# A change to a kernel

A Trainium2 kernel in raw Bass. Each change is traced through the code before it is run; then its result is given, and at the end why.

## The inputs

The reference program's inputs, by name, type and shape:

~~~text
x: float32 [16, 512, 128]
adj: float32 [16, 512, 512]
nodemask: float32 [16, 512]
L0_gnn_weight: float32 [256, 128]
L0_gnn_bias: float32 [128]
L1_gnn_weight: float32 [5, 128, 128]
L1_gnn_w_ih: float32 [384, 128]
L1_gnn_w_hh: float32 [384, 128]
L1_gnn_b_ih: float32 [384]
L1_gnn_b_hh: float32 [384]
~~~

## The kernel

This version passes the check below. Parts that the changes do not touch are left out, as marked.

~~~python
from contextlib import ExitStack
import concourse.bass as bass
from concourse import mybir
ALU = mybir.AluOpType
ACT = mybir.ActivationFunctionType
F32 = mybir.dt.float32
F32R = mybir.dt.float32r
P = 128
LAYERS = 5
LN_EPS = 1e-5
ROW_EPS = 1e-8
UNITS = ((0, 0), (1, 2), (2, 4), (0, 1), (1, 3))
# ... lines 13 to 31 left out
        unit is not None and unit[1] in layers
# ... lines 33 to 36 left out
class Window:
    def __init__(self, batches, first, trip=None):
        self.batches, self.first, self.trip = batches, first, trip
# ... lines 40 to 69 left out
        after = (self, slot + 1) if slot + 1 < SLOTS else (Window(self.batches, self.first + 1, self.trip), 0)
# ... lines 71 to 76 left out
    def prepares(self):
        return -1 <= self.first < self.batches - 1
    def finishes(self):
        return 3 <= self.first < self.batches + 3
    def ramps(self):
        return self.first < 2
# ... lines 83 to 89 stand in the diff
        return self.value(lambda n: count(self.batches, n, slot, layers))
    def carried(self, slot):
        return self.units(slot, range(LAYERS - 1))
    def turned(self, slot):
        return self.units(slot, range(1, LAYERS))
    def until_made(self, slot, layers=range(LAYERS)):
# ... lines 96 to 100 left out
    def prepared(self, each, k):
        return self.value(lambda n: each * (n + 1) + k)
# ... lines 103 to 113 left out
def program(nc, x, xt, adj, adjt, mask, w0, b0, wlt, wiht, whht, gru_b, out):
    B, N, D = x.shape
    C = N // P
    G = 3
    assert D == P and N == 512 and wlt.shape[0] == LAYERS and B >= 6
    with ExitStack() as ctx:
        def sb(name, shape, dtype=F32):
            return ctx.enter_context(nc.sbuf_tensor(name, shape, dtype))
        def bank(name):
            return ctx.enter_context(nc.psum_tensor(name, [P, 512], F32))
        def sem(name):
            return ctx.enter_context(nc.semaphore(name))
        ident = sb("ident", [P, P])
        zeros = sb("zeros", [P, P])
        minus_half = sb("minus_half", [P, C])
        first_sigmoid = sb("first_sigmoid", [P, C])
        mask_cols = sb("mask_cols", [P, B * C])
        bias0 = sb("bias0", [P, D])
        gru_bias = sb("gru_bias", [P, 2 * G])
        bih_cols, bhh_cols = gru_bias[:, 0:G], gru_bias[:, G:2 * G]
        rz_bias = sb("rz_bias", [P, 2])
        w0_in = sb("w0_in", [P, 2 * D])
        w0_hi = sb("w0_hi", [P, 2 * D], F32R)
        w0_lo = sb("w0_lo", [P, 2 * D], F32R)
        wih_t = sb("wih_t", [P, G * D])
        whh_t = sb("whh_t", [P, G * D])
        wl_t = sb("wl_t", [P, LAYERS, D])
        whh_hi = sb("whh_hi", [P, G * D], F32R)
        whh_lo = sb("whh_lo", [P, G * D], F32R)
        wc_hi = sb("wc_hi", [P, LAYERS, G * D], F32R)
# ... lines 144 to 152 stand in the diff
        h_hi = [sb(f"h_hi{i}", [P, N], F32R) for i in range(LAYERS)]
        h_lo = [sb(f"h_lo{i}", [P, N], F32R) for i in range(LAYERS)]
        adjt_hi = sb("adjt_hi", [P, C, N], F32R)
        adjt_lo = sb("adjt_lo", [P, C, N], F32R)
        xt_hi = sb("xt_hi", [P, N], F32R)
        xt_lo = sb("xt_lo", [P, N], F32R)
        y_hi = sb("y_hi", [P, C, D], F32R)
        y_lo = sb("y_lo", [P, C, D], F32R)
        own = sb("own", [P, C, D])
        sum_of = sb("sum_of", [P, C, N])
        mean_t = sb("mean_t", [P, N])
        row_sum = sb("row_sum", [P, C])
        row_eps = sb("row_eps", [P, C])
        row_inv = sb("row_inv", [P, C])
        pre1 = sb("pre1", [P, C, D])
        stats1 = sb("stats1", [P, C, 6])
        mv1 = sb("mv1", [P, C, 2])
        var1 = sb("var1", [P, C])
        rstd1 = sb("rstd1", [P, C])
        x1 = sb("x1", [P, C, D])
        tok_hi = sb("tok_hi", [P, N], F32R)
        tok_lo = sb("tok_lo", [P, N], F32R)
# ... lines 175 to 185 left out
        cent2 = sb("cent2", [P, C, D])
        y_out = sb("y_out", [P, C, D])
        ps_tok = bank("ps_tok")
        ps_hn, ps_r, ps_z, ps_in = bank("ps_hn"), bank("ps_r"), bank("ps_z"), bank("ps_in")
        ps_b = [bank(f"ps_b{i}") for i in range(3)]
# ... lines 191 to 196 stand in the diff
        s_xt_in = sem("s_xt_in")
# ... lines 198 to 204 stand in the diff
        s_xt_hi = sem("s_xt_hi")
        s_xt_lo = sem("s_xt_lo")
        s_adjt_hi = sem("s_adjt_hi")
        s_adjt_lo = sem("s_adjt_lo")
        s_row_sum = sem("s_row_sum")
        s_rinv = sem("s_rinv")
        s_xw = sem("s_xw")
        s_y_hi = sem("s_y_hi")
        s_own = sem("s_own")
        s_nsum = sem("s_nsum")
        s_nsum_out = sem("s_nsum_out")
        s_nsum_tok = sem("s_nsum_tok")
        s_mixed = sem("s_mixed")
        s_pre1 = sem("s_pre1")
        s_stats1 = sem("s_stats1")
        s_mv1 = sem("s_mv1")
        s_var1 = sem("s_var1")
        s_rstd1 = sem("s_rstd1")
        s_x1 = sem("s_x1")
        s_x1_kept = sem("s_x1_kept")
        s_x1_hi = sem("s_x1_hi")
        s_x1_lo = sem("s_x1_lo")
        s_x1t = sem("s_x1t")
        s_h0 = sem("s_h0")
        s_h0_hi = sem("s_h0_hi")
        s_h0_lo = sem("s_h0_lo")
        s_edges = sem("s_edges")
# ... lines 232 to 234 left out
        s_agg = sem("s_agg")
# ... lines 236 to 254 left out
        s_var2 = sem("s_var2")
        s_rstd2 = sem("s_rstd2")
        s_cent2 = sem("s_cent2")
        s_out = sem("s_out")
# ... lines 259 to 271 stand in the diff
            def load_xt(b):
                sp.dma_start(xt_in[:], xt[b]).then_inc(s_xt_in, 16)
            def load_adjt(b):
                sp.dma_start(adjt_in[:], adjt[b].rearrange("(c p) m -> p c m", p=P)).then_inc(s_adjt_in, 16)
            def load_x(b):
                sp.dma_start(x_in[:], x[b].rearrange("(c p) d -> p c d", p=P)).then_inc(s_x_in, 16)
# ... lines 278 to 295 stand in the diff
                    y = x1 if w.first == B + 2 else y_out
                    sp.dma_start(out[w.batch(3)].rearrange("(c p) d -> p c d", p=P), y[:]).then_inc(s_stored, 16)
                if w.loads():
# ... lines 299 to 308 stand in the diff
            for n in range(B - 2, B + 3):
                window(Window(B, n))
            sp.wait_ge(s_stored, 16 * (B + 1))
        @block.gpsimd
        def _(pool):
            pool.sem_inc(s_cent2, 1)
            nc.gpsimd.memset(zeros[:], 0.0).then_inc(s_const, 1)
            nc.gpsimd.memset(minus_half[:], -0.5).then_inc(s_const, 1)
            pool.wait_ge(s_const, 2)
            nc.gpsimd.affine_select(out=ident[:], in_=zeros[:], compare_op=ALU.not_equal, fill=1.0, base=0,
                                    pattern=[[-1, P]], channel_multiplier=1).then_inc(s_const, 1)
# ... lines 320 to 327 stand in the diff
                def rstd1_of_batch():
                    pool.wait_ge(s_var1, w.prepared(1, 1))
                    nc.gpsimd.tensor_tensor(rstd1[:], var1[:], minus_half[:], ALU.pow).then_inc(s_rstd1, 1)
                def last_norm():
                    var, rstd = (var1, rstd1) if w.first == B + 2 else (var2, rstd2)
# ... lines 333 to 345 left out
                for slot in range(SLOTS):
# ... lines 347 to 368 left out
                    if slot == 4 and w.prepares() and not w.ramps():
                        pool.wait_ge(s_h0_hi, w.prepared(1, 1))
                        nc.gpsimd.tensor_tensor(h_lo[0][:], h[0][:], raw(h_hi[0][:]),
                                                ALU.subtract).then_inc(s_h0_lo, 1)
                    if w.unit(slot):
                        pool.wait_ge(s_z, w.units(slot + 1))
# ... lines 375 to 415 stand in the diff
                def h0_of_batch():
                    act.wait_ge(s_x1t, w.prepared(1, 1))
                    evacuate(h[0][:], ps_b[1][:]).then_inc(s_h0, 1)
                def h0_hi_of_batch():
                    act.wait_ge(s_h0, w.prepared(1, 1))
# ... lines 421 to 423 left out
                for slot in range(SLOTS):
                    made = w.unit_before(slot)[1] + 1 if w.unit_before(slot) else None
# ... lines 426 to 431 left out
                    if w.unit(slot):
                        act.wait_ge(s_agg, w.units(slot + 1))
                        evacuate(agg_hi[:], ps_tok[:]).then_inc(s_agg_hi, 1)
                    if w.prepares():
                        if slot == 0 and w.makes_parts():
# ... lines 437 to 458 stand in the diff
                                     x1[:].rearrange("p c d -> p (c d)")).then_inc(s_x1_kept, 1)
                    if w.next_turned(slot):
                        v, s = w.next_turned(slot)
                        act.wait_ge(s_tok, v.turned(s + 1))
                        evacuate(tok_hi[:], ps_tok[:]).then_inc(s_tok_hi, 1)
                    if w.unit_before(slot) and made < LAYERS:
                        act.wait_ge(s_h, w.units(slot))
# ... lines 466 to 488 stand in the diff
                    if w.prepares() and slot == 4:
                        if w.ramps():
                            h0_of_batch()
                        h0_hi_of_batch()
                    if w.unit(slot):
                        act.wait_ge(s_z_sum, w.units(slot + 1))
                        if w.first > 0 or slot > 0:
                            act.wait_ge(s_h, w.units(slot))
                        nc.scalar.activation(z_gate[:], ps_z[:], ACT.Sigmoid, bias=rz_bias[:, 1:2]).then_inc(s_z, 1)
                    if w.prepares():
                        if slot == 0 and w.first >= 1:
# ... lines 500 to 571 stand in the diff
                    if w.first < B + 2:
                        dve.wait_ge(s_cent2, w.freed())
                    b = w.batch(3)
                    for c in range(C):
                        last = nc.vector.scalar_tensor_tensor(
# ... lines 577 to 604 left out
                for slot in range(SLOTS):
# ... lines 606 to 609 left out
                    if slot == 0 and 0 <= w.first < 3:
                        dve.wait_ge(s_h0_hi, w.young(1, 1))
                        low_part(h_lo[0][:], h[0][:], h_hi[0][:]).then_inc(s_h0_lo, 1)
                    if w.prepares():
                        if slot == 0 and w.makes_parts():
                            xt_lo_of_batch()
# ... lines 616 to 642 stand in the diff
                    if w.unit_before(slot):
                        dve.wait_ge(s_n, w.units(slot))
                        nc.vector.scalar_tensor_tensor(out=ps_in[:], in0=z_gate[:], scalar=1.0, in1=ps_in[:],
                                                       op0=ALU.subtract, op1=ALU.mult).then_inc(s_zm1n, 1)
                    if w.unit(slot):
                        dve.wait_ge(s_agg_hi, w.units(slot + 1))
                        low_part(agg_lo[:], ps_tok[:], agg_hi[:]).then_inc(s_agg_lo, 1)
# ... lines 650 to 661 stand in the diff
                    if w.unit_before(slot):
# ... lines 663 to 684 stand in the diff
                        moments2()
                        if w.first == B + 2:
                            v = Window(B, B + 1)
                            dve.wait_ge(s_stored, v.freed(16))
# ... lines 689 to 698 left out
                    if w.prepares():
                        if slot == 0 and w.makes_parts():
                            xw_parts(0)
                        if slot == 1:
                            dve.wait_ge(s_rinv, w.prepared(2, 1))
                            nc.vector.reciprocal(row_inv[:], row_eps[:]).then_inc(s_rinv, 1)
                            if not w.ramps():
                                if w.first >= 3:
# ... lines 707 to 721 stand in the diff
            def turn(dst, src):
                return nc.tensor.transpose(dst, src, ident[:])
            def split_product(dst, lhs_hi, lhs_lo, rhs_hi, rhs_lo, start, stop):
# ... lines 725 to 764 stand in the diff
                ring = [pe.snap(w.batch(back) % RING) if w.first - back >= 0 else None for back in range(3)]
                def edges_from(c, back):
                    return edges[:, bass.ds(ring[back], 1), c, :].rearrange("p o m -> p (o m)")
                def state_products(slot):
                    layer = w.unit(slot)[1]
# ... lines 770 to 776 stand in the diff
                    own = w.home(slot)
                    if w.first > 0 or slot > 0:
                        pe.wait_ge(s_rhn, w.units(slot))
                    gate(ps_hn, 2, h_hi[own], h_lo[own], whh_hi, whh_lo, True, True)
# ... lines 781 to 784 left out
                def last_state():
# ... lines 786 to 788 left out
                    for c in range(C):
                        last = turn(ps_b[1][:, c * P:(c + 1) * P], h[LAYERS][:, c * P:(c + 1) * P])
                    last.then_inc(s_last, 1)
                for slot in range(SLOTS):
                    unit = w.unit(slot)
                    layer = w.unit(slot)[1] if w.unit(slot) else None
# ... lines 795 to 801 stand in the diff
                            pe.wait_ge(s_tok_lo, w.turned(slot + 1))
                        for c in range(C):
                            nc.tensor.matmul(ps_tok[:], tok_hi[:, c * P:(c + 1) * P], edges_from(c, unit[0]),
                                             start=c == 0, stop=False)
                        if layer == 0:
                            pe.wait_ge(s_x1_lo, w.young(1, 1))
                        for c in range(C):
# ... lines 809 to 824 stand in the diff
                        state_products(slot)
                    if slot == 1 and w.idles():
                        last_state()
                    if w.prepares() and slot == 4 and not w.ramps():
# ... lines 829 to 831 left out
                    if w.next_turned(slot):
# ... lines 833 to 835 left out
                        for c in range(C):
                            last = turn(ps_tok[:, c * P:(c + 1) * P], h[t][:, c * P:(c + 1) * P])
                        last.then_inc(s_tok, 1)
# ... lines 839 to 852 stand in the diff
                        gate(ps_z, 1, agg_hi, agg_lo, wi_hi, wi_lo, False, True).then_inc(s_z_sum, 1)
                        if w.first > 0 or slot > 0:
                            pe.wait_ge(s_h, w.units(slot))
                        gate(ps_in, 2, agg_hi, agg_lo, wi_hi, wi_lo, True, True).then_inc(s_in_sum, 1)
# ... lines 857 to 868 stand in the diff
    import numpy as _np
    import concourse.bacc as _bacc
    from concourse import mybir as _mybir
    from concourse.bass_utils import run_bass_kernel_spmd as _run
    x, adj, nodemask = _np.asarray(x), _np.asarray(adj), _np.asarray(nodemask)
# ... lines 874 to 896 left out
~~~

## The check

Each version is built for the chip and then run in the instruction-level simulator with its race detector on. The run must end, and the outputs must be finite and agree with the reference within bounds. A version can fail by a data race, a semaphore race, a deadlock, NaN or inf, wrong values, a read of memory that it has not written, or a refusal by the build. The simulator fills memory that was never written with NaN and refuses most reads of bytes that still belong to an earlier tile.

## Change 1, to the kernel above

~~~diff
--- before.py
+++ after.py
@@ -83,7 +83,7 @@
     def leads(self):
         return self.first < 1
     def makes_parts(self):
-        return self.prepares() and self.first != 0
+        return self.prepares() and self.first > 0
     def loads(self):
         return -1 <= self.first < self.batches - 2
     def units(self, slot, layers=range(LAYERS)):
@@ -144,9 +144,12 @@
         wc_lo = sb("wc_lo", [P, LAYERS, G * D], F32R)
         adj_in = sb("adj_in", [P, C, N])
         adjt_in = sb("adjt_in", [P, C, N])
+        second_adj = sb("second_adj", [P, C, N])
+        second_adjt = sb("second_adjt", [P, C, N])
         xt_in = sb("xt_in", [P, N])
         x_in = sb("x_in", [P, C, D])
         RING, KEPT = 4, 4
+        WARM = 16
         edges = sb("edges", [P, RING, C, N], F32R)
         x1_kept = sb("x1_kept", [P, KEPT, C, D])
         h = [sb(f"h{i}", [P, N]) for i in range(LAYERS + 1)]
@@ -191,6 +194,7 @@
         s_small = sem("s_small")
         s_bias0 = sem("s_bias0")
         s_weights = sem("s_weights")
+        s_whh_in = sem("s_whh_in")
         s_adj_in = sem("s_adj_in")
         s_adjt_in = sem("s_adjt_in")
         s_x_in = sem("s_x_in")
@@ -198,7 +202,11 @@
         s_stored = sem("s_stored")
         s_const = sem("s_const")
         s_w0 = sem("s_w0")
+        s_first_adjt = [sem(f"s_first_adjt{j}") for j in range(C)]
+        s_first_adj = [sem(f"s_first_adj{c}") for c in range(C)]
+        s_first_y = sem("s_first_y")
         s_whh = sem("s_whh")
+        s_rz = sem("s_rz")
         s_w_prod = sem("s_w_prod")
         s_wc_hi = sem("s_wc_hi")
         s_wc_lo = sem("s_wc_lo")
@@ -259,13 +267,13 @@
         def raw(ap):
             return ap.bitcast(F32)
         def all_windows(window, eng):
-            for n in range(-1, 3):
+            for n in range(3):
                 window(Window(B, n))
             with eng.Fori(0, B - 4) as trip:
                 window(Window(B, 3, trip))
             for n in range(B - 1, B + 3):
                 window(Window(B, n))
-        product_bank = (ps_hn, ps_in, ps_tok, ps_r, ps_z)
+        product_bank = (ps_tok, ps_in, ps_hn, ps_r, ps_z)
         block = ctx.enter_context(nc.Block())
         @block.sync
         def _(sp):
@@ -278,18 +286,31 @@
             def load_adj(b):
                 sp.dma_start(adj_in[:], adj[b].rearrange("(c p) m -> p c m", p=P)).then_inc(s_adj_in, 16)
             sp.sem_inc(s_stored, 16)
-            load_xt(0)
             sp.dma_start(w0_in[:].rearrange("p (k d) -> p k d", k=2),
                          w0.rearrange("(k p) d -> p k d", p=P)).then_inc(s_w0, 16)
-            load_adjt(0)
-            load_adj(0)
+            load_xt(0)
+            for j in range(C):
+                sp.dma_start(adjt_in[:, j, :], adjt[0][j * P:(j + 1) * P, :]).then_inc(s_first_adjt[j], 16)
+            for c in range(C):
+                sp.dma_start(adj_in[:, c, :], adj[0][c * P:(c + 1) * P, :]).then_inc(s_first_adj[c], 16)
+            sp.sem_inc(s_adjt_in, 16)
+            sp.sem_inc(s_adj_in, 16)
+            sp.dma_start(wih_t[:], wiht).then_inc(s_weights, 16)
+            sp.dma_start(wl_t[:], wlt.rearrange("l p d -> p l d")).then_inc(s_weights, 16)
             load_x(0)
+            sp.dma_start(whh_t[:], whht).then_inc(s_whh_in, 16)
+            sp.wait_ge(s_xt_lo, 1)
+            load_xt(1)
+            sp.dma_start(second_adjt[:], adjt[1].rearrange("(c p) m -> p c m", p=P)).then_inc(s_adjt_in, 16)
+            sp.dma_start(second_adj[:], adj[1].rearrange("(c p) m -> p c m", p=P)).then_inc(s_adj_in, 16)
+            sp.wait_ge(s_pre1, 1)
+            load_x(1)
             def window(w):
                 if w.loads():
                     b = w.batch(-2)
                     sp.wait_ge(s_xt_lo, w.prepared(1, 1))
                     load_xt(b)
-                    sp.wait_ge(s_adjt_lo, w.prepared(C, C))
+                    sp.wait_ge(s_adjt_lo, w.prepared(C, C) if w.first > 0 else C)
                     load_adjt(b)
                 if w.finishes():
                     sp.wait_ge(s_out, w.finished(1, 1))
@@ -299,10 +320,10 @@
                     b = w.batch(-2)
                     sp.wait_ge(s_pre1, w.prepared(1, 1))
                     load_x(b)
-                    sp.wait_ge(s_row_sum, w.prepared(C, C))
-                    sp.wait_ge(s_edges, w.prepared(C, C))
+                    sp.wait_ge(s_row_sum, w.prepared(C, C) if w.first > 0 else C)
+                    sp.wait_ge(s_edges, w.prepared(C, C) if w.first > 0 else C)
                     load_adj(b)
-            for n in range(-1, 3):
+            for n in range(3):
                 window(Window(B, n))
             with sp.Fori(0, B - 5) as trip:
                 window(Window(B, 3, trip))
@@ -320,8 +341,19 @@
             pool.dma_start(bias0[:], b0.partition_broadcast(P)).then_inc(s_bias0, 16)
             pool.dma_start(gru_bias[:], gru_b).then_inc(s_small, 16)
             pool.dma_start(mask_cols[:], mask).then_inc(s_small, 16)
+            def first():
+                pool.wait_ge(s_whh, 1)
+                nc.gpsimd.tensor_tensor(whh_lo[:], whh_t[:], raw(whh_hi[:]), ALU.subtract).then_inc(s_whh, 1)
+                pool.wait_ge(s_var1, 1)
+                nc.gpsimd.tensor_tensor(rstd1[:], var1[:], minus_half[:], ALU.pow).then_inc(s_rstd1, 1)
+                pool.wait_ge(s_xt_hi, 2)
+                nc.gpsimd.tensor_tensor(xt_lo[:], xt_in[:], raw(xt_hi[:]), ALU.subtract).then_inc(s_xt_lo, 1)
+                for j in range(C):
+                    pool.wait_ge(s_adjt_hi, C + j + 1)
+                    nc.gpsimd.tensor_tensor(adjt_lo[:, j, :], second_adjt[:, j, :], raw(adjt_hi[:, j, :]),
+                                            ALU.subtract).then_inc(s_adjt_lo, 1)
             def window(w):
-                def adjt_lo_of(j, w=w):
+                def adjt_lo_of(j):
                     pool.wait_ge(s_adjt_hi, w.prepared(C, j + 1))
                     nc.gpsimd.tensor_tensor(adjt_lo[:, j, :], adjt_in[:, j, :], raw(adjt_hi[:, j, :]),
                                             ALU.subtract).then_inc(s_adjt_lo, 1)
@@ -375,41 +407,63 @@
                         nc.gpsimd.tensor_tensor(z_h[:], z_gate[:], h[own][:], ALU.mult).then_inc(s_zh, 1)
                     if slot == w.end_slot() and w.finishes() and not w.prepares() and not w.idles():
                         last_norm()
-                    if slot == 1 and w.first == -1:
-                        adjt_lo_of(0, Window(B, 0))
-                        adjt_lo_of(1, Window(B, 0))
                     if slot == 3 and w.leads():
                         rstd1_of_batch()
-                    if slot == 4 and w.first == -1:
-                        adjt_lo_of(2, Window(B, 0))
-                        adjt_lo_of(3, Window(B, 0))
+            first()
             all_windows(window, pool)
         @block.scalar
         def _(act):
             act.wait_ge(s_const, 2)
             nc.scalar.activation(first_sigmoid[:], minus_half[:], ACT.Sigmoid)
-            act.dma_start(wih_t[:], wiht).then_inc(s_weights, 16)
-            act.dma_start(wl_t[:], wlt.rearrange("l p d -> p l d")).then_inc(s_weights, 16)
-            act.dma_start(whh_t[:], whht).then_inc(s_weights, 16)
             def evacuate(dst, src):
                 return nc.scalar.activation(dst, src, ACT.Copy)
-            def weights():
+            def y_hi_of(half, made):
+                act.wait_ge(s_xw, made)
+                evacuate(y_hi[:, 2 * half:2 * half + 2, 0:D],
+                         ps_b[half][:].rearrange("p (c k d) -> p c k d", c=2, k=2)[:, :, 1, :]).then_inc(s_y_hi, 1)
+            def row_sum_of(c, of):
+                nc.scalar.activation(sum_of[:, c, :], of[:, c, :], ACT.Copy,
+                                     accum_out=row_sum[:, c:c + 1]).then_inc(s_row_sum, 1)
+            def first():
+                act.wait_ge(s_w0, 16)
+                evacuate(w0_hi[:], w0_in[:]).then_inc(s_w0, 1)
+                act.wait_ge(s_xt_in, 16)
+                evacuate(xt_hi[:], xt_in[:]).then_inc(s_xt_hi, 1)
+                for half in range(2):
+                    for j in (2 * half, 2 * half + 1):
+                        act.wait_ge(s_first_adjt[j], 16)
+                        evacuate(adjt_hi[:, j, :], adjt_in[:, j, :]).then_inc(s_adjt_hi, 1)
+                    y_hi_of(half, half + 1)
+                for c in range(C):
+                    if c == C - 1:
+                        act.wait_ge(s_nsum, 1)
+                        evacuate(mean_t[:], ps_b[2][:]).then_inc(s_nsum_out, 1)
+                    act.wait_ge(s_first_adj[c], 16)
+                    row_sum_of(c, adj_in)
+                act.wait_ge(s_whh_in, 16)
+                evacuate(whh_hi[:], whh_t[:]).then_inc(s_whh, 1)
                 for l in range(LAYERS):
                     act.wait_ge(s_w_prod, l + 1)
                     evacuate(wc_hi[:, l, :], product_bank[l][:, 0:G * D]).then_inc(s_wc_hi, 1)
+                act.wait_ge(s_xt_in, 32)
+                evacuate(xt_hi[:], xt_in[:]).then_inc(s_xt_hi, 1)
+                act.wait_ge(s_adjt_in, 32)
+                for j in range(C):
+                    evacuate(adjt_hi[:, j, :], second_adjt[:, j, :]).then_inc(s_adjt_hi, 1)
+                act.wait_ge(s_x1, C)
+                evacuate(tok_hi[:], x1[:].rearrange("p c d -> p (c d)")).then_inc(s_x1_hi, 1)
+                act.wait_ge(s_x1t, 1)
+                evacuate(h[0][:], ps_b[1][:]).then_inc(s_h0, 1)
+                act.wait_ge(s_h0, 1)
+                evacuate(h_hi[0][:], h[0][:]).then_inc(s_h0_hi, 1)
+                evacuate(x1_kept[:, 0, :, :].rearrange("p c d -> p (c d)"),
+                         x1[:].rearrange("p c d -> p (c d)")).then_inc(s_x1_kept, 1)
             def window(w):
                 def adjt_hi_of(j):
                     evacuate(adjt_hi[:, j, :], adjt_in[:, j, :]).then_inc(s_adjt_hi, 1)
-                def xt_hi_of_batch(w=w):
+                def xt_hi_of_batch():
                     act.wait_ge(s_xt_in, w.prepared(16, 16))
                     evacuate(xt_hi[:], xt_in[:]).then_inc(s_xt_hi, 1)
-                def row_sum_of(c):
-                    nc.scalar.activation(sum_of[:, c, :], adj_in[:, c, :], ACT.Copy,
-                                         accum_out=row_sum[:, c:c + 1]).then_inc(s_row_sum, 1)
-                def y_hi_of(half, w=w):
-                    act.wait_ge(s_xw, w.prepared(2, half + 1))
-                    evacuate(y_hi[:, 2 * half:2 * half + 2, 0:D],
-                             ps_b[half][:].rearrange("p (c k d) -> p c k d", c=2, k=2)[:, :, 1, :]).then_inc(s_y_hi, 1)
                 def mean_t_of_batch():
                     act.wait_ge(s_nsum, w.prepared(1, 1))
                     evacuate(mean_t[:], ps_b[2][:]).then_inc(s_nsum_out, 1)
@@ -437,22 +491,20 @@
                             act.wait_ge(s_adjt_in, w.prepared(16, 16))
                             adjt_hi_of(0)
                             adjt_hi_of(1)
-                            if w.first == -1:
-                                adjt_hi_of(2)
-                                adjt_hi_of(3)
                         if slot == 0 and w.first == 0:
-                            act.wait_ge(s_adj_in, w.prepared(16, 16))
-                            row_sum_of(0)
-                            row_sum_of(1)
-                        if slot == 1 and w.first != 0:
+                            y_hi_of(0, w.prepared(2, 1))
+                            y_hi_of(1, w.prepared(2, 2))
+                        if slot == 1 and w.first == 0:
+                            for c in range(C):
+                                row_sum_of(c, second_adj)
+                        if slot == 1 and w.first > 0:
                             act.wait_ge(s_adj_in, w.prepared(16, 16))
                             for c in range(C):
-                                row_sum_of(c)
+                                row_sum_of(c, adj_in)
                         if slot == 1 and w.leads():
                             mean_t_of_batch()
                         if slot == 4:
-                            if w.first >= 0:
-                                act.wait_ge(s_agg, w.units(slot + 1))
+                            act.wait_ge(s_agg, w.units(slot + 1))
                             act.wait_ge(s_x1, w.prepared(C, C))
                             evacuate(tok_hi[:], x1[:].rearrange("p c d -> p (c d)")).then_inc(s_x1_hi, 1)
                             evacuate(x1_kept[:, bass.ds(kept, 1), :, :].rearrange("p o c d -> p (o c d)"),
@@ -466,23 +518,16 @@
                         new = w.home_made(slot)
                         evacuate(h_hi[new][:], h[new][:]).then_inc(s_h_hi, 1)
                     if w.makes_parts() and slot == 0:
-                        y_hi_of(0)
-                        y_hi_of(1)
-                    if w.first == -1 and slot == 0:
-                        weights()
+                        y_hi_of(0, w.prepared(2, 1))
+                        y_hi_of(1, w.prepared(2, 2))
                     if w.prepares() and slot == 4 and not w.ramps():
                         h0_of_batch()
                     if w.prepares() and slot == 1 and not w.leads():
                         mean_t_of_batch()
-                    if w.first == -1 and slot == 1:
-                        xt_hi_of_batch(Window(B, 0))
-                        act.wait_ge(s_adjt_in, Window(B, 0).prepared(16, 16))
-                        for j in range(C):
-                            adjt_hi_of(j)
-                        y_hi_of(0, Window(B, 0))
-                        y_hi_of(1, Window(B, 0))
                     if w.unit(slot):
                         act.wait_ge(s_r_sum, w.units(slot + 1))
+                        if w.first == 0 and slot == 0:
+                            act.wait_ge(s_rz, 1)
                         if w.first > 0 or slot > 0:
                             act.wait_ge(s_rhn, w.units(slot))
                         nc.scalar.activation(r_gate[:], ps_r[:], ACT.Sigmoid, bias=rz_bias[:, 0:1]).then_inc(s_r, 1)
@@ -500,72 +545,103 @@
                             adjt_hi_of(2)
                             adjt_hi_of(3)
                         if slot == 0 and w.first == 0:
-                            row_sum_of(2)
-                            row_sum_of(3)
+                            act.wait_ge(s_adj_in, w.prepared(16, 16))
+            first()
             all_windows(window, act)
         @block.vector
         def _(dve):
             def low_part(dst, src, hi):
                 return nc.vector.tensor_tensor(dst, src, raw(hi), ALU.subtract)
-            dve.wait_ge(s_w0, 16)
-            nc.vector.tensor_copy(w0_hi[:], w0_in[:]).then_inc(s_w0, 1)
-            dve.wait_ge(s_w0, 17)
-            low_part(w0_lo[:], w0_in[:], w0_hi[:]).then_inc(s_w0, 1)
-            def weights():
-                dve.wait_ge(s_small, 2 * 16)
-                nc.vector.tensor_tensor(rz_bias[:], bih_cols[:, 0:2], bhh_cols[:, 0:2], ALU.add).then_inc(s_whh, 1)
-                dve.wait_ge(s_weights, 3 * 16)
-                nc.vector.tensor_copy(whh_hi[:], whh_t[:]).then_inc(s_whh, 1)
-                dve.wait_ge(s_whh, 2)
-                low_part(whh_lo[:], whh_t[:], whh_hi[:]).then_inc(s_whh, 1)
-                for l in range(LAYERS):
+            def product_low(layers):
+                for l in layers:
                     dve.wait_ge(s_wc_hi, l + 1)
                     low_part(wc_lo[:, l, :], product_bank[l][:, 0:G * D], wc_hi[:, l, :]).then_inc(s_wc_lo, 1)
+            def parts(half):
+                return ps_b[half][:].rearrange("p (c k d) -> p c k d", c=2, k=2)
+            def own_of(half):
+                nc.vector.tensor_tensor(own[:, 2 * half:2 * half + 2, :], parts(half)[:, :, 0, :],
+                                        bias0[:].rearrange("p (o d) -> p o d", o=1).to_broadcast([P, 2, D]),
+                                        ALU.add).then_inc(s_own, 1)
+            def row_inverse(made):
+                dve.wait_ge(s_row_sum, C * made)
+                nc.vector.tensor_scalar(row_eps[:], row_sum[:], ROW_EPS, None, ALU.add).then_inc(s_rinv, 1)
+            def first():
+                w = Window(B, -1)
+                dve.wait_ge(s_w0, 17)
+                low_part(w0_lo[:], w0_in[:], w0_hi[:]).then_inc(s_w0, 1)
+                dve.wait_ge(s_xt_hi, 1)
+                low_part(xt_lo[:], xt_in[:], xt_hi[:]).then_inc(s_xt_lo, 1)
+                for half in range(2):
+                    for j in (2 * half, 2 * half + 1):
+                        dve.wait_ge(s_adjt_hi, j + 1)
+                        low_part(adjt_lo[:, j, :], adjt_in[:, j, :], adjt_hi[:, j, :]).then_inc(s_adjt_lo, 1)
+                    dve.wait_ge(s_y_hi, half + 1)
+                    low_part(y_lo[:, 2 * half:2 * half + 2, 0:D], parts(half)[:, :, 1, :],
+                             y_hi[:, 2 * half:2 * half + 2, 0:D]).then_inc(s_first_y, 1)
+                dve.wait_ge(s_bias0, 16)
+                own_of(0)
+                own_of(1)
+                for c in range(C):
+                    dve.wait_ge(s_first_adj[c], 16)
+                    nc.vector.tensor_scalar(edges[:, 0, c, :], adj_in[:, c, :], 0.0, None,
+                                            ALU.not_equal).then_inc(s_edges, 1)
+                row_inverse(1)
+                dve.wait_ge(s_rinv, 1)
+                nc.vector.reciprocal(row_inv[:], row_eps[:]).then_inc(s_rinv, 1)
+                mean_parts(w)
+                residual(w)
+                stats1_of(range(C))
+                dve.wait_ge(s_stats1, C)
+                moments1(w)
+                product_low((0, 1))
+                norm1(w)
+                product_low((2,))
+                dve.wait_ge(s_x1_hi, 1)
+                low_part(tok_lo[:], x1[:].rearrange("p c d -> p (c d)"), tok_hi[:]).then_inc(s_x1_lo, 1)
+                product_low((3, 4))
+                dve.wait_ge(s_small, 2 * 16)
+                nc.vector.tensor_tensor(rz_bias[:], bih_cols[:, 0:2], bhh_cols[:, 0:2], ALU.add).then_inc(s_rz, 1)
+            def mean_parts(w):
+                dve.wait_ge(s_nsum_tok, w.prepared(1, 1))
+                dve.wait_ge(s_rinv, w.prepared(2, 2))
+                for c in range(C):
+                    last = nc.vector.scalar_tensor_tensor(
+                        out=ps_b[0][:, c * D:(c + 1) * D], in0=ps_b[0][:, c * D:(c + 1) * D],
+                        scalar=row_inv[:, c:c + 1], in1=own[:, c, :], op0=ALU.mult, op1=ALU.add)
+                last.then_inc(s_mixed, 1)
+            def residual(w):
+                dve.wait_ge(s_x_in, w.prepared(16, 16))
+                dve.wait_ge(s_mixed, w.prepared(1, 1))
+                nc.vector.scalar_tensor_tensor(out=pre1[:], in0=ps_b[0][:].rearrange("p (c d) -> p c d", c=C),
+                                               scalar=0.0, in1=x_in[:],
+                                               op0=ALU.max, op1=ALU.add).then_inc(s_pre1, 1)
+                dve.wait_ge(s_pre1, w.prepared(1, 1))
+            def stats1_of(cs):
+                for c in cs:
+                    nc.vector.bn_stats(stats1[:, c, :], pre1[:, c, :]).then_inc(s_stats1, 1)
+            def moments1(w):
+                for c in range(C):
+                    nc.vector.bn_aggr(mv1[:, c, :], stats1[:, c, :]).then_inc(s_mv1, 1)
+                dve.wait_ge(s_mv1, w.prepared(C, C))
+                nc.vector.tensor_scalar(var1[:], mv1[:, :, 1], LN_EPS, None, ALU.add).then_inc(s_var1, 1)
+            def norm1(w):
+                dve.wait_ge(s_rstd1, w.prepared(1, 1))
+                for c in range(C):
+                    nc.vector.tensor_scalar(x1[:, c, :], pre1[:, c, :], mv1[:, c, 0:1],
+                                            rstd1[:, c:c + 1], ALU.subtract, ALU.mult).then_inc(s_x1, 1)
             def window(w):
-                def xt_lo_of_batch(w=w):
+                def xt_lo_of_batch():
                     dve.wait_ge(s_xt_hi, w.prepared(1, 1))
                     low_part(xt_lo[:], xt_in[:], xt_hi[:]).then_inc(s_xt_lo, 1)
-                def xw_parts(half, w=w):
-                    ps = ps_b[half][:].rearrange("p (c k d) -> p c k d", c=2, k=2)
-                    if w.first < 0:
-                        dve.wait_ge(s_bias0, 16)
+                def xw_parts(half):
                     dve.wait_ge(s_y_hi, w.prepared(2, half + 1))
-                    low_part(y_lo[:, 2 * half:2 * half + 2, 0:D], ps[:, :, 1, :], y_hi[:, 2 * half:2 * half + 2, 0:D])
-                    nc.vector.tensor_tensor(own[:, 2 * half:2 * half + 2, :], ps[:, :, 0, :],
-                                            bias0[:].rearrange("p (o d) -> p o d", o=1).to_broadcast([P, 2, D]),
-                                            ALU.add).then_inc(s_own, 1)
-                def mean_parts():
-                    dve.wait_ge(s_nsum_tok, w.prepared(1, 1))
-                    dve.wait_ge(s_rinv, w.prepared(2, 2))
-                    for c in range(C):
-                        last = nc.vector.scalar_tensor_tensor(
-                            out=ps_b[0][:, c * D:(c + 1) * D], in0=ps_b[0][:, c * D:(c + 1) * D],
-                            scalar=row_inv[:, c:c + 1], in1=own[:, c, :], op0=ALU.mult, op1=ALU.add)
-                    last.then_inc(s_mixed, 1)
-                def norm1():
-                    dve.wait_ge(s_rstd1, w.prepared(1, 1))
-                    for c in range(C):
-                        nc.vector.tensor_scalar(x1[:, c, :], pre1[:, c, :], mv1[:, c, 0:1],
-                                                rstd1[:, c:c + 1], ALU.subtract, ALU.mult).then_inc(s_x1, 1)
-                def residual():
-                    dve.wait_ge(s_x_in, w.prepared(16, 16))
-                    dve.wait_ge(s_mixed, w.prepared(1, 1))
-                    nc.vector.scalar_tensor_tensor(out=pre1[:], in0=ps_b[0][:].rearrange("p (c d) -> p c d", c=C),
-                                                   scalar=0.0, in1=x_in[:],
-                                                   op0=ALU.max, op1=ALU.add).then_inc(s_pre1, 1)
-                    dve.wait_ge(s_pre1, w.prepared(1, 1))
-                def moments1():
-                    for c in range(C):
-                        nc.vector.bn_aggr(mv1[:, c, :], stats1[:, c, :]).then_inc(s_mv1, 1)
-                    dve.wait_ge(s_mv1, w.prepared(C, C))
-                    nc.vector.tensor_scalar(var1[:], mv1[:, :, 1], LN_EPS, None, ALU.add).then_inc(s_var1, 1)
-                def stats1_of(cs):
-                    for c in cs:
-                        nc.vector.bn_stats(stats1[:, c, :], pre1[:, c, :]).then_inc(s_stats1, 1)
+                    low_part(y_lo[:, 2 * half:2 * half + 2, 0:D], parts(half)[:, :, 1, :],
+                             y_hi[:, 2 * half:2 * half + 2, 0:D])
+                    own_of(half)
                 def edges_of(cs):
                     for c in cs:
                         nc.vector.tensor_scalar(edges[:, bass.ds(ring, 1), c, :].rearrange("p o m -> p (o m)"),
-                                                adj_in[:, c, :], 0.0, None, ALU.not_equal).then_inc(s_edges, 1)
+                                                (adj_in if w.first > 0 else second_adj)[:, c, :], 0.0, None, ALU.not_equal).then_inc(s_edges, 1)
                 def pre2_of_batch():
                     dve.wait_ge(s_last, w.finished(1, 1))
                     dve.wait_ge(s_x1_kept, w.finished(1, 1))
@@ -616,27 +692,22 @@
                         if slot == 1 and w.makes_parts():
                             xw_parts(1)
                         if slot == 2 and w.leads():
-                            mean_parts()
-                            if w.first == -1:
-                                xt_lo_of_batch(Window(B, 0))
+                            mean_parts(w)
                         if slot == 2 and not w.ramps():
                             edges_of((2,))
                         if slot == 4 and w.leads():
-                            residual()
+                            residual(w)
                             stats1_of(range(C))
                             dve.wait_ge(s_stats1, w.prepared(C, C))
-                            moments1()
-                            if w.first == -1:
-                                xw_parts(0, Window(B, 0))
-                                xw_parts(1, Window(B, 0))
+                            moments1(w)
                         if slot == 3 and not w.ramps():
-                            residual()
+                            residual(w)
                             stats1_of((0, 1))
                         if slot == 4 and w.first == 1:
                             dve.wait_ge(s_stats1, w.prepared(C, C))
-                            moments1()
+                            moments1(w)
                         if slot == 4 and not w.ramps():
-                            norm1()
+                            norm1(w)
                     if slot == 2 and w.idles():
                         dve.wait_ge(s_end_read, w.finished(1, 1))
                         stats2_of((0, 1, 2))
@@ -650,12 +721,10 @@
                     if slot == 1 and w.idles():
                         pre2_of_batch()
                     if slot == 4 and w.ramps():
-                        norm1()
-                        if w.first == -1:
-                            edges_of(range(2, C))
+                        norm1(w)
                     if slot == 0 and w.first == 0:
-                        dve.wait_ge(s_adj_in, w.prepared(16, 16))
-                        edges_of(range(C))
+                        xw_parts(0)
+                        xw_parts(1)
                     if w.prepares() and slot == 3 and not w.ramps():
                         stats1_of((2, 3))
                         dve.wait_ge(s_stats1, w.prepared(C, C))
@@ -663,22 +732,19 @@
                         dve.wait_ge(s_zh, w.units(slot))
                         dve.wait_ge(s_zm1n, w.units(slot))
                         nc.vector.tensor_tensor(h[w.home_made(slot)][:], z_h[:], ps_in[:], ALU.subtract).then_inc(s_h, 1)
-                    if w.first == -1 and slot == 1:
-                        weights()
                     if w.prepares():
                         if slot == 2 and not w.leads():
-                            mean_parts()
+                            mean_parts(w)
                             if not w.ramps():
                                 edges_of((3,))
                         if slot == 3 and not w.ramps():
-                            moments1()
+                            moments1(w)
                     if slot == 1 and w.finishes() and not w.idles():
                         pre2_of_batch()
                         if slot == w.end_slot():
                             stats2_of_batch()
                     if w.prepares() and slot == 1:
-                        dve.wait_ge(s_row_sum, w.prepared(C, C))
-                        nc.vector.tensor_scalar(row_eps[:], row_sum[:], ROW_EPS, None, ALU.add).then_inc(s_rinv, 1)
+                        row_inverse(w.prepared(1, 1))
                     if w.finishes() and slot == w.end_slot() and not w.idles():
                         if slot > 1:
                             stats2_of_batch()
@@ -707,15 +773,16 @@
                                     dve.wait_ge(s_agg, w.last_layers())
                                 edges_of((0, 1))
                     if slot == 2 and w.first == 1:
-                        residual()
+                        residual(w)
                     if w.unit(slot):
                         dve.wait_ge(s_r, w.units(slot + 1))
                         nc.vector.scalar_tensor_tensor(out=r_hn[:], in0=ps_hn[:], scalar=bhh_cols[:, 2:3],
                                                        in1=r_gate[:], op0=ALU.add, op1=ALU.mult).then_inc(s_rhn, 1)
                     if slot == 2 and w.first == 1:
                         stats1_of(range(C))
-                    if slot == 1 and w.ramps() and w.first != 0:
-                        edges_of(range(2) if w.first == -1 else range(C))
+                    if slot == 1 and w.first == 1 or slot == 3 and w.first == 0:
+                        edges_of(range(C))
+            first()
             all_windows(window, dve)
         @block.tensor
         def _(pe):
@@ -725,40 +792,54 @@
                 nc.tensor.matmul(dst, lhs_hi, rhs_hi, start=start, stop=False)
                 nc.tensor.matmul(dst, lhs_hi, rhs_lo, start=False, stop=False)
                 return nc.tensor.matmul(dst, lhs_lo, rhs_hi, start=False, stop=stop)
-            def weights():
-                pe.wait_ge(s_weights, 3 * 16)
+            def sums_by_tokens(made):
+                pe.wait_ge(s_nsum_out, made)
+                for c in range(C):
+                    last = turn(ps_b[0][:, c * P:(c + 1) * P], mean_t[:, c * P:(c + 1) * P])
+                last.then_inc(s_nsum_tok, 1)
+            def own_products(half):
+                for c in range(2):
+                    ts = slice((2 * half + c) * P, (2 * half + c + 1) * P)
+                    last = split_product(ps_b[half][:, c * 2 * D:(c + 1) * 2 * D], xt_hi[:, ts], xt_lo[:, ts],
+                                         w0_hi[:], w0_lo[:], True, True)
+                last.then_inc(s_xw, 1)
+            def neighbour_sums(js, made):
+                for j in js:
+                    pe.wait_ge(s_adjt_lo, made + j + 1)
+                    last = split_product(ps_b[2][:], y_hi[:, j, :], y_lo[:, j, :], adjt_hi[:, j, :],
+                                         adjt_lo[:, j, :], j == 0, j == C - 1)
+                return last
+            def x1_turn():
+                for c in range(C):
+                    last = turn(ps_b[1][:, c * P:(c + 1) * P], x1[:, c, :])
+                last.then_inc(s_x1t, 1)
+            def first():
+                pe.wait_ge(s_const, 3)
+                for _ in range(WARM):
+                    turn(ps_z[:, 0:P], zeros[:])
+                pe.wait_ge(s_w0, 18)
+                pe.wait_ge(s_xt_lo, 1)
+                own_products(0)
+                own_products(1)
+                pe.wait_ge(s_first_y, 1)
+                neighbour_sums((0, 1), 0)
+                pe.wait_ge(s_first_y, 2)
+                neighbour_sums((2, 3), 0).then_inc(s_nsum, 1)
+                pe.wait_ge(s_own, 1)
+                sums_by_tokens(1)
+                pe.wait_ge(s_weights, 2 * 16)
                 for l in range(LAYERS):
                     nc.tensor.matmul(product_bank[l][:, 0:G * D], wl_t[:, l, :], wih_t[:],
                                      start=True, stop=True).then_inc(s_w_prod, 1)
-            pe.wait_ge(s_const, 3)
-            pe.wait_ge(s_w0, 18)
+                pe.wait_ge(s_own, 2)
+                pe.wait_ge(s_x1, C)
+                x1_turn()
             def window(w):
-                def sums_by_tokens():
-                    pe.wait_ge(s_nsum_out, w.prepared(1, 1))
-                    for c in range(C):
-                        last = turn(ps_b[0][:, c * P:(c + 1) * P], mean_t[:, c * P:(c + 1) * P])
-                    last.then_inc(s_nsum_tok, 1)
                 def first_state():
                     pe.wait_ge(s_x1, w.prepared(C, C))
                     if w.finishes():
                         pe.wait_ge(s_end_read, w.finished(1, 1))
-                    if w.first == -1:
-                        pe.wait_ge(s_own, 4)
-                    for c in range(C):
-                        last = turn(ps_b[1][:, c * P:(c + 1) * P], x1[:, c, :])
-                    last.then_inc(s_x1t, 1)
-                def own_products(half):
-                    for c in range(2):
-                        ts = slice((2 * half + c) * P, (2 * half + c + 1) * P)
-                        last = split_product(ps_b[half][:, c * 2 * D:(c + 1) * 2 * D], xt_hi[:, ts], xt_lo[:, ts],
-                                             w0_hi[:], w0_lo[:], True, True)
-                    last.then_inc(s_xw, 1)
-                def neighbour_sums(js):
-                    for j in js:
-                        pe.wait_ge(s_adjt_lo, w.prepared(C, j + 1))
-                        last = split_product(ps_b[2][:], y_hi[:, j, :], y_lo[:, j, :], adjt_hi[:, j, :],
-                                             adjt_lo[:, j, :], j == 0, j == C - 1)
-                    return last
+                    x1_turn()
                 def gate(dst, g, hi, lo, weights_hi, weights_lo, start, stop):
                     gs = slice(g * D, (g + 1) * D)
                     return split_product(dst[:], weights_hi[:, gs], weights_lo[:, gs], hi[:], lo[:], start, stop)
@@ -770,7 +851,7 @@
                     if layer == 0:
                         if w.first == 0:
                             pe.wait_ge(s_wc_lo, LAYERS)
-                            pe.wait_ge(s_whh, 3)
+                            pe.wait_ge(s_whh, 2)
                         pe.wait_ge(s_h0_lo, w.young(1, 1))
                     else:
                         pe.wait_ge(s_h_lo, w.until_made(slot, range(LAYERS - 1)))
@@ -795,7 +876,7 @@
                     if unit:
                         if layer == 0:
                             if w.first == 0:
-                                pe.wait_ge(s_wc_lo, LAYERS)
+                                pe.wait_ge(s_wc_lo, 1)
                             pe.wait_ge(s_edges, w.young(C, C))
                             pe.wait_ge(s_x1_hi, w.young(1, 1))
                         else:
@@ -809,16 +890,19 @@
                             last = nc.tensor.matmul(ps_tok[:], tok_lo[:, c * P:(c + 1) * P],
                                                     edges_from(c, unit[0]), start=False, stop=c == C - 1)
                         last.then_inc(s_agg, 1)
-                    if w.first == -1 and slot == 1:
-                        weights()
+                    if w.first == 0 and slot == 0:
+                        pe.wait_ge(s_xt_lo, 2)
+                        pe.wait_ge(s_pre1, 1)
+                        pe.wait_ge(s_h0, 1)
+                        own_products(0)
+                        own_products(1)
                     if w.prepares():
                         if slot == 1:
                             pe.wait_ge(s_own, w.prepared(2, 1))
-                            if w.first >= 0:
-                                pe.wait_ge(s_nsum_out, w.prepared(1, 0))
-                            neighbour_sums((0, 1))
+                            pe.wait_ge(s_nsum_out, w.prepared(1, 0))
+                            neighbour_sums((0, 1), w.prepared(C, 0))
                         if slot == 2 and not w.leads():
-                            sums_by_tokens()
+                            sums_by_tokens(w.prepared(1, 1))
                     if slot == 1 and w.finishes() and not w.idles():
                         last_state()
                     if unit:
@@ -839,14 +923,13 @@
                     if w.prepares():
                         if slot == 0 and w.makes_parts():
                             pe.wait_ge(s_xt_lo, w.prepared(1, 1))
-                            if w.first >= 0:
-                                pe.wait_ge(s_pre1, w.prepared(1, 0))
-                                pe.wait_ge(s_h0, w.prepared(1, 0))
+                            pe.wait_ge(s_pre1, w.prepared(1, 0))
+                            pe.wait_ge(s_h0, w.prepared(1, 0))
                             own_products(0)
                             own_products(1)
                         if slot == 1:
                             pe.wait_ge(s_own, w.prepared(2, 2))
-                            neighbour_sums((2, 3)).then_inc(s_nsum, 1)
+                            neighbour_sums((2, 3), w.prepared(C, 0)).then_inc(s_nsum, 1)
                     if unit:
                         wi_hi, wi_lo = wc_hi[:, layer, :], wc_lo[:, layer, :]
                         gate(ps_r, 0, agg_hi, agg_lo, wi_hi, wi_lo, False, True).then_inc(s_r_sum, 1)
@@ -857,12 +940,8 @@
                     if slot == 4 and w.ramps():
                         first_state()
                     if slot == 1 and w.leads():
-                        sums_by_tokens()
-                        if w.first == -1:
-                            pe.wait_ge(s_xt_lo, 2)
-                            pe.wait_ge(s_pre1, 1)
-                            own_products(0)
-                            own_products(1)
+                        sums_by_tokens(w.prepared(1, 1))
+            first()
             all_windows(window, pe)
 def kernel(x, adj, nodemask, L0_gnn_weight, L0_gnn_bias, L1_gnn_weight, L1_gnn_w_ih, L1_gnn_w_hh, L1_gnn_b_ih,
            L1_gnn_b_hh):
~~~

### Trace

1. The hunks, in order.
   - `makes_parts` becomes `first > 0`.
   - New SBUF `second_adj` and `second_adjt`, plus `WARM`.
   - New semaphores `s_whh_in`, `s_first_adjt[j]`, `s_first_adj[c]`, `s_first_y`, `s_rz`.
   - `all_windows` starts at 0. `product_bank` becomes (tok, in, hn, r, z).
   - SP: chunked loads of batch 0, loads of batch 1 into the second buffers, and `sem_inc` of 16 on `s_adjt_in` and `s_adj_in`. Window 0 waits for `C` instead of `prepared(C, C)`.
   - Pool, ACT, DVE and PE each gain `first()`. Window -1 branches go.
   - DVE: helpers move out, and edges of batch 1 move to window 0 slot 3.
   - PE: warm transposes in `ps_z`, the `s_wc_lo` wait becomes 1 before the first aggregate, and `s_whh` becomes 2.

2. Space. Each new buffer takes 4*512*4 = 8 KiB per partition, 16 KiB together. Printed buffers sum to about 184 KiB with them. Lines 175 to 185 hide at most about eight 2 KiB tiles, so the total is near 201 KiB, under the roughly 208 KiB the Trainium skill gives for SBUF. No refusal shows here.

3. Weights. `s_w0` goes DMA 16, ACT 17, DVE 18, and the waits are 16, 17, 18. `s_whh` goes ACT `whh_hi` 1, then Pool `whh_lo` 2 after waiting for 1. `s_weights` collects two DMAs, but its only wait is for the total 32. `rz_bias` is read by ACT after `s_rz` 1. These close.

4. Product banks. Could the first aggregate overwrite a product still being read? It writes `ps_tok`, which is product 0, and waits `s_wc_lo` 1, posted by the DVE read after the ACT read. `ps_hn` is written by `state_products` only after `s_wc_lo` 5. Warm transposes in `ps_z` precede product 4 on PE, whose matmuls the skill page on TensorE describes as completing in program order. Closed.

5. Batch 0 chain.
   - PE `own_products` needs `s_xt_lo` 1 and posts `s_xw` 1, 2.
   - ACT `y_hi_of` posts 1, 2, and DVE then posts `s_first_y` 1, 2.
   - `neighbour_sums` waits `s_adjt_lo` 1..4, and `s_nsum` is 1.
   - ACT posts `s_nsum_out` 1, and PE needs `s_own` 1 before it reuses `ps_b[0]`.
   - DVE posts `s_rinv` 1 and 2, then `mean_parts` waits `s_nsum_tok` 1 and `s_rinv` 2.
   - `x1_turn` waits `s_own` 2 and `s_x1` 4 before reusing `ps_b[1]`.

   Does DVE wait on something behind itself? `norm1` needs `s_rstd1` 1 from Pool, which needs `s_whh` 1 and `s_var1` 1. ACT posts the former before its `s_x1` wait. No cycle.

6. Batch 1 parts. ACT rewrites `xt_hi` after `s_w_prod` 5, hence after the batch 0 own products on PE. It rewrites `adjt_hi` after `s_nsum` 1. Pool rewrites the low parts behind `s_xt_hi` 2 and `s_adjt_hi` 5..8. In window 0, PE waits `s_xt_lo` 2, `s_pre1` 1 and `s_h0` 1 before writing `ps_b[0]` and `ps_b[1]`, and ACT waits `s_xw` 3 and 4. PE then uses `made` = 4 and waits `s_adjt_lo` 5..8. Counts agree.

7. Edges of batch 1. DVE reads `second_adj` at window 0 slot 3 with no direct wait. It passed `row_inverse(2)`, which waits `s_row_sum` 8, and ACT reached that after `s_adj_in` 32. Written data is ordered before the read.

8. SP `s_adj_in`. Base 16 comes from `sem_inc`, `second_adj` brings 32, and `load_adj(2)` brings 48. SP issues `load_adj(2)` only after `s_pre1` 2. That needs `s_rinv` 4, so `s_row_sum` 8, so the ACT wait for 32 has passed. No mixing.

9. SP `s_xt_in`. `load_xt(1)` waits `s_xt_lo` 1, and `load_xt(2)` waits `s_xt_lo` 2, which Pool posts after `s_xt_hi` 2, which follows the ACT wait for 32. Closed.

10. SP `s_adjt_in`. Base 16 comes from `sp.sem_inc(s_adjt_in, 16)`. The `second_adjt` DMA adds 16. Window 0 then runs `sp.wait_ge(s_xt_lo, 2)`, `load_xt(2)`, `sp.wait_ge(s_adjt_lo, w.prepared(C, C) if w.first > 0 else C)` with value 4, and `load_adjt(2)` with another 16. Is the `second_adjt` transfer known to have landed by then?
    - `s_adjt_lo` 4 comes from DVE on batch 0, which reads only `adjt_in`.
    - `s_pre1` 1 is also batch 0.
    - `s_xt_lo` 2 comes from Pool after `s_xt_hi` 2, and ACT posts that just before `act.wait_ge(s_adjt_in, 32)`. It does not follow that wait.

    So no wait on SP's path includes the 32.

11. Consequence. Two DMAs, one into `second_adjt` and one into `adjt_in`, may be in flight on `s_adjt_in` while ACT waits for 32. From 16, any 16 of their 32 engine increments can meet it. The Trainium skill's DMA page warns of this: two DMAs in flight sharing one semaphore can satisfy a wait before the earlier one has fully landed, and one queue does not order them. ACT would then evacuate `second_adjt` early. In the old form SP waited for the low parts of the preceding batch, which implied its load. In window 1, value 12 restores that.

12. Does the bytes' reuse itself race? `adjt_in` of batch 0 is free at `s_adjt_lo` 4, so the data side of `load_adjt(2)` is safe. Only the semaphore is shared wrongly.

13. Remaining places. `x1` of batch 1 is written after `s_agg_hi` 1, which follows ACT's copy to `x1_kept`. `x1_turn` was read out before `s_h0` 1. `tok_lo` of batch 0 is now written in `first()`. The unchanged window line for `tok_lo` is among the left-out lines and stays undecided.

14. Weighing. Data, banks and waits otherwise close. The fault met first is the wait for `s_adjt_in` 32, which increments of either `second_adjt` or `load_adjt(2)` can meet. In ordinary timing the earlier transfer lands long before, so values would be right, and only a detector that treats the DMAs as unordered reports it. The forecast is a semaphore race, with some chance that the detector orders one queue's DMAs and the version passes.

Verdict before the run: it fails with a semaphore race (chance of passing: 40 in 100).

### Result

The version failed with a semaphore race.

~~~text
SemaphoreRace: SP (I-78) increments semaphore 105:s_adjt_in from 32 to 48 and is not ordered after Activation (I-428)'s wait for it >= 32, which can be met by SP (I-71) (incremented it to 32) and also by this update: on hardware the wait may pass after either.
~~~

## Trying a fix

Trace steps 10 and 11 found this fault. Activation (I-428) is `act.wait_ge(s_adjt_in, 32)`; SP (I-71) is the `second_adjt` load reaching 32; SP (I-78) is window 0's `load_adjt(b)` from 32 to 48, which SP issues without knowing that the earlier load landed.

~~~diff
--- before.py
+++ after.py
@@ -306,4 +306,5 @@
             sp.wait_ge(s_pre1, 1)
             load_x(1)
+            sp.wait_ge(s_adjt_in, 32)
             def window(w):
                 if w.loads():
~~~

SP now issues `load_adjt(2)` only after the 16 of `sem_inc` and the 16 of `second_adjt` have arrived, so its increments follow everything that the wait for 32 counted. The `second_adjt` load is already issued, so no deadlock is added; no count or space changes. `s_adj_in`, `s_xt_in` and `s_x_in` are ordered by the waits of the preceding batch. What remains is a second fault in left-out lines, such as the window's `tok_lo` line. Chance of passing: 82 in 100.

The patched version passed the check.

The run confirms that ordering `load_adjt(2)` after the two increments that the wait for 32 counts is enough; the patched version was not run on a chip. This cures the fault, since SP itself now knows that `second_adjt` has landed. Placed before `window`, the wait also holds back `load_xt(2)`, which did not need it. The left-out lines the forecast feared, such as the `tok_lo` line, brought no fault in this run.

## Why change 1 failed

An increment that a wait for at least a count did not count is safe if it is ordered after that wait, or after the increments that the wait counted; here it was ordered after neither. Before the change, SP waited in window 0 for `w.prepared(C, C)`, that is 8. The low parts of batch 1 bring that count, and they follow ACT's wait for that batch's load.

A chip could be harmed. If increments of both loads met the wait, ACT could read unfinished `second_adjt` bytes; not run.

The trace in hindsight. Steps 10 and 11 decided it, and both hold. The recounts of `s_adjt_lo` 4 in window 0 and 12 in window 1, `s_row_sum` 8 and `s_rinv` 4 hold too. Step 2's "at most about eight 2 KiB tiles" rested on left-out lines, and step 13 left `tok_lo` open for the same reason; the patched version passed with both as they were. Step 14's "In ordinary timing the earlier transfer lands long before" is a guess that no run shows. The result settles its doubt whether the detector orders DMAs of one queue enough to excuse this wait: it does not.

To carry over. When a load is redirected to a second buffer but keeps its semaphore, and the issuer's guard before the next load is lowered, trace whether that guard still implies that the consumer passed its wait on the earlier count, or at least that the earlier load has landed.
